# A change to a kernel

A Trainium2 kernel in raw Bass. Each change is traced through the code before it is run; then its result is given, and at the end why.

## The inputs

From the reference program:

~~~python
kernel_name = 'mk_metaformer_d1_conv_nchw384_r4_fc019b'
~~~

The reference program's inputs, by name, type and shape:

~~~text
x: float32 [1, 96, 48, 48]
L0_conv_w_qkv: float32 [288, 96]
L0_conv_b_qkv: float32 [288]
L0_conv_w_dw: float32 [288, 1, 3, 3]
L0_conv_b_dw: float32 [288]
L0_conv_w_proj: float32 [96, 96]
L0_conv_b_proj: float32 [96]
L0_conv_temperature: float32 [8, 1, 1]
L0_conv_a1: float32 [1]
L0_conv_a2: float32 [1]
L0_conv_a3: float32 [1]
L0_conv_a4: float32 [1]
L0_ffn_gate_w: float32 [96, 4]
L0_ffn_gate_b: float32 [4]
L0_ffn_w1: float32 [4, 96, 384]
L0_ffn_b1: float32 [4, 384]
L0_ffn_w2: float32 [4, 384, 96]
L0_ffn_b2: float32 [4, 96]
~~~

## The kernel

This version passes the check below. Parts that the changes do not touch are left out, as marked.

~~~python
import concourse.bass as bass
from concourse import mybir
from contextlib import ExitStack
F32 = mybir.dt.float32
F32R = mybir.dt.float32r
BF16 = mybir.dt.bfloat16
I32 = mybir.dt.int32
ALU = mybir.AluOpType
ACT = mybir.ActivationFunctionType
AX = mybir.AxisListType
C = 96
IMG = 48
TOK = IMG * IMG
POOL = IMG // 2
PIX = POOL * POOL
PAD = POOL + 2
HEADS = 8
DH = C // HEADS
KEEP = (DH // 2, DH * 2 // 3, DH * 3 // 4, DH * 4 // 5)
E = 4
HID = 4 * C
HT = HID // 128
NH = E * HT
CH = 384
NCH = TOK // CH
TPC = CH // 128
NT = TOK // 128
# ... lines 28 to 40 stand in the diff
TURNS_IN_FIRST = ((), (), (), (1,), (2,), (3, 4))
# ... lines 42 to 48 stand in the diff
HB = 3
BANK = 512
TB = PIX // C
HP = PIX // 2
P_QKV = 0
P_PROJ = P_QKV + 3 * C
P_GATE = P_PROJ + C
# ... lines 56 to 61 left out
P_A = P_TEMP + 1
P_B2 = P_A + 4
P_END = P_B2 + E
# ... lines 65 to 67 left out
K_CEN = K_TRI + DH * DH
K_END = K_CEN + XW
# ... lines 70 to 78 left out
def finished(q):
    return tuple(e for e in range(E) if (HT * e + HT - 1) // 2 == q)
# ... lines 81 to 93 left out
    return not is_chunk(c, 0) and p in HIGH_BY_SCALAR
def pairs_until(c, p):
    return (divmod(n, NPAIR) for n in range(c * NPAIR + p + 1))
# ... lines 97 to 107 left out
def is_chunk(c, n):
    return isinstance(c, int) and c == n
def build(nc, x, xt, par, b1, w1, w2, const, gbias, gates, out):
    ctx = ExitStack()
    with ctx:
        def sb(name, shape, dt=F32):
            return ctx.enter_context(nc.sbuf_tensor(name, shape, dt))
        def sem(name):
            return ctx.enter_context(nc.semaphore(name))
        psum = ctx.enter_context(nc.psum_tensor("psum", [128, 8 * BANK], F32))
        def bank(b, rows=C, cols=BANK, at=0):
            return psum[0:rows, b * BANK + at:b * BANK + at + cols]
        xs = sb("xs", [C, TOK])
        pars = sb("pars", [C + 1, P_END])
# ... lines 122 to 126 left out
        w1_hi = sb("w1_hi", [C + 1, E * HID], F32R)
        w1_lo = sb("w1_lo", [C + 1, E * HID], F32R)
        w2s = sb("w2s", [128, NH * C])
# ... lines 130 to 135 left out
        khat = sb("khat", [C, PIX])
# ... lines 137 to 140 left out
        xn_hi = sb("xn_hi", [C + 1, TOK], F32R)
        xn_lo = sb("xn_lo", [C + 1, TOK], F32R)
        var = sb("var", [128, NT])
# ... lines 144 to 149 left out
        qkc = sb("qkc", [C, 2 * PIX])
        qkT = sb("qkT", [C, 2 * PIX])
        vc = sb("vc", [C, PIX])
# ... lines 153 to 159 left out
        sqj = sb("sqj", [C, PIX])
        qpart = sb("qpart", [C, PIX])
        ssq = sb("ssq", [C, 4])
        n2 = sb("n2", [C, 2])
# ... lines 164 to 166 left out
        rnorm = sb("rnorm", [C, 2])
# ... lines 168 to 181 left out
        attT = sb("attT", [C, C])
        go = sb("go", [C + 1, TOK])
        pr = sb("pr", [C, PIX])
# ... lines 185 to 192 left out
        gb = sb("gb", [C, E * CH])
        hf = sb("hf", [128, 2 * 2 * CH])
        h_hi = sb("h_hi", [128, HB * 2 * CH], F32R)
        h_whole = sb("h_whole", [128, HB * 2 * CH])
        h_lo = sb("h_lo", [128, HB * 2 * CH], F32R)
        y0 = sb("y0", [C, KEPT * CH])
        yg = sb("yg", [C, E * CH])
        x_in = sem("x_in")
        xt_in = [sem(f"xt_in{i}") for i in range(3)]
        gbias_in = sem("gbias_in")
        par_in, ident_in, cst_in, w1_in, w2_in = sem("par_in"), sem("ident_in"), sem("cst_in"), sem("w1_in"), sem("w2_in")
        ones_set = sem("ones_set")
        idle_set = sem("idle_set")
        dw_split = sem("dw_split")
        kp_split = sem("kp_split")
        lastrow_set, go_set = sem("lastrow_set"), sem("go_set")
        diag_set, qd_set = sem("diag_set"), sem("qd_set")
        qp_split = sem("qp_split")
        w_split = sem("w_split")
        w_high = sem("w_high")
        dve_chain = sem("dve_chain")
        ln = [{n: sem(f"ln{i}_{n}") for n in
               ("stats", "rstd", "by_vector", "by_scalar", "turned", "hi", "lo")} for i in range(2)]
        xn_copied = sem("xn_copied")
        x2_prefilled, x2T_done, raw_taken = sem("x2_prefilled"), sem("x2T_done"), sem("raw_taken")
        wx_mm, wx_set = sem("wx_mm"), sem("wx_set")
        qkv_done, pool_done = sem("qkv_done"), sem("pool_done")
        kconv_done, k_ready = sem("kconv_done"), sem("k_ready")
        qmm_done, qconv_done = sem("qmm_done"), sem("qconv_done")
        vtap_done, v_ready, qtap_done = sem("vtap_done"), sem("v_ready"), sem("qtap_done")
        ssq_done, knorm_done, khat_ready = sem("ssq_done"), sem("knorm_done"), sem("khat_ready")
        qkT_done, qkT_copied = sem("qkT_done"), sem("qkT_copied")
        score_done = sem("score_done")
        nmax_done, exp_done = sem("nmax_done"), sem("exp_done")
        att_ready, attT_done, attT_copied = sem("att_ready"), sem("attT_done"), sem("attT_copied")
        av_done, gelu_o, proj_done, proj_ready = sem("av_done"), sem("gelu_o"), sem("proj_done"), sem("proj_ready")
        x2_ready = sem("x2_ready")
        gsub_done, gexp_done, gate_done = sem("gsub_done"), sem("gexp_done"), sem("gate_done")
        gT_done, gT_copied = sem("gT_done"), sem("gT_copied")
        l1_done, gelu_done, h_split, l2_done = sem("l1_done"), sem("gelu_done"), sem("h_split"), sem("l2_done")
        hi_copied = sem("hi_copied")
# ... lines 234 to 239 stand in the diff
        def padded(g):
            return pooled[:, g * PAD * PAD:(g + 1) * PAD * PAD].rearrange("p (a b) -> p a b", b=PAD)
        def tap(g, t, r0=0, rows=POOL):
            dy, dx = divmod(t, 3)
            return padded(g)[:, r0 + dy:r0 + dy + rows, dx:dx + POOL]
        def by_tile(t):
            return t[:, :].rearrange("p (t e) -> p t e", e=E)
        def per_expert(t):
            return t[:, :].unsqueeze(2).broadcast_to([128, NT, E])
# ... lines 249 to 254 left out
        def x2_tile(k, n=C, at=0):
            b, t = (7, k) if k < TPC else (4 + (k - TPC) // XP, (k - TPC) % XP)
            return bank(b, 128, n, at=t * XW + at)
        def bank_tiles(b):
            return range(TPC) if b == 7 else range(TPC + (b - 4) * XP, TPC + (b - 3) * XP)
        def wait_normalised(engine, tiles):
            for order, which in ((BY_VECTOR_2, "by_vector"), (BY_SCALAR_2, "by_scalar")):
                last = max((order.index(k) + 1 for k in tiles if k in order), default=0)
                if last:
                    engine.wait_ge(ln[1][which], last)
        def tap_of(t, ap, b):
            dy, dx = divmod(t, 3)
            r = b * POOL // 2 + dy
            return ap[:, :].rearrange("p (a b) -> p a b", b=PAD)[:, r:r + POOL // 2, dx:dx + POOL]
        def x2_views(ap, c):
            px = CH // 4
            xv = cols(xs, c).rearrange("p (n f) -> p n f", f=4)
# ... lines 272 to 277 stand in the diff
        def _(sp):
            for i in range(3):
                sp.dma_start(xT[:, xt_part(i)], xt[:, xt_part(i)]).then_inc(xt_in[i], 16)
            sp.wait_ge(xt_in[2], 16)
            sp.dma_start(w1s[0:C, :].rearrange("p (e h) -> p e h", e=E),
                         w1.rearrange("e d h -> d e h")).then_inc(w1_in, 16)
            sp.dma_start(w1s[C:C + 1, :], b1).then_inc(w1_in, 16)
            sp.dma_start(w2s[:, :].rearrange("p (j d) -> p j d", d=C),
                         w2.rearrange("e (t p) d -> p (e t) d", p=128)).then_inc(w2_in, 16)
            sp.dma_start(xs[:, :], x).then_inc(x_in, 16)
            sp.dma_start(gbs[:, :], gbias).then_inc(gbias_in, 16)
            sp.wait_ge(gT_copied, 1)
            sp.dma_start(gates.rearrange("e (t p) -> t e p", p=128), gateT[:, :]).then_inc(gates_out, 16)
            sp.wait_ge(gates_out, 16)
            for c in range(NCH + 1):
                if c < NCH:
                    for e in range(E):
# ... lines 295 to 304 stand in the diff
                return pool.tensor_tensor(dst, src, hi.bitcast(F32), ALU.subtract).then_inc(done, 1)
            pool.memset(pooled[:, :], 0.0).then_inc(ones_set, 1)
            pool.wait_ge(ones_set, 1)
            pool.memset(go[C:C + 1, :], 1.0).then_inc(go_set, 1)
            pool.wait_ge(go_set, 1)
            pool.wait_ge(par_in, 32)
            pool.wait_ge(dw_split, 1)
            low(dw_lo[:, :], pars[0:C, P_DW:P_DW + 27], dw_hi[:, :], dw_split)
            pool.wait_ge(dw_split, 2)
            pool.wait_ge(ident_in, 16)
            def low_diagonal(t):
                pool.tensor_scalar(diag_lo[:, t * C:(t + 1) * C], ident[0:C, 0:C],
                                   dw_lo[:, 9 + t:10 + t].bitcast(F32), None, ALU.mult).then_inc(diag_set, 1)
            for t in range(9):
                low_diagonal(t)
            for t in range(Q_TAPS, 9):
                pool.tensor_scalar(qd_lo[:, t * C:(t + 1) * C], ident[0:C, 0:C],
                                   dw_lo[:, t:t + 1].bitcast(F32), None, ALU.mult).then_inc(qd_set, 1)
            pool.wait_ge(ln[0]["by_vector"], NT - 3 * len(BY_SCALAR))
# ... lines 324 to 332 left out
            pool.wait_ge(x2_prefilled, 1)
            pool.wait_ge(proj_ready, 2)
            pool.wait_ge(raw_taken, 2)
            for c in range(NCH):
# ... lines 337 to 339 left out
                pool.tensor_tensor(xv, xv, pv, ALU.add).then_inc(x2_ready, 1)
            pool.wait_ge(x2_ready, NCH)
            for c in range(NCH):
                for e in range(E if c < NCH - 1 else E - 1):
                    pool.wait_ge(y_gated, c * E + e + 1)
                    if e:
                        pool.wait_ge(acc_done, c * E + e)
                    pool.tensor_tensor(cols(xs, c), cols(xs, c), cols(yg, e), ALU.add).then_inc(acc_done, 1)
        @block.scalar
        def _(act):
            act.dma_start(pars[0:C, :], par[0:C, :]).then_inc(par_in, 16)
            act.dma_start(pars[C:C + 1, :], par[C:C + 1, :]).then_inc(par_in, 16)
# ... lines 352 to 354 left out
            act.activation(dw_hi[:, :], pars[0:C, P_DW:P_DW + 27], ACT.Copy).then_inc(dw_split, 1)
            act.wait_ge(go_set, 1)
            act.activation(xn_lo[C:C + 1, :], go[C:C + 1, :], ACT.Copy, scale=0.0).then_inc(lastrow_set, 1)
            act.wait_ge(ident_in, 16)
            for t in range(9):
                w = P_DW + 9 + t
                act.activation(diag_hi[:, t * C:(t + 1) * C], ident[0:C, 0:C], ACT.Copy,
                               scale=pars[0:C, w:w + 1]).then_inc(diag_set, 1)
            act.wait_ge(wx_mm, 1)
            act.activation(cst[0:C, K_CEN + C:K_END], bank(6, cols=E), ACT.Copy).then_inc(wx_set, 1)
            def normalise(c):
                act.wait_ge(ln[0]["rstd"], 1 if c * TPC < FIRST else 2)
                for k in range(c * TPC, (c + 1) * TPC):
                    act.activation(xnT[:, k * C:(k + 1) * C], xT[:, k * C:(k + 1) * C], ACT.Identity,
                                   scale=seed[:, k:k + 1], bias=nmr[:, k:k + 1]).then_inc(ln[0]["by_scalar"], 1)
            def normalise_x2(k):
                act.activation(xnT[:, k * C:(k + 1) * C], x2_tile(k), ACT.Copy,
                               scale=seed[:, k:k + 1]).then_inc(ln[1]["by_scalar"], 1)
            def copy_turned(c):
                act.wait_ge(ln[0]["turned"], c + 1)
                act.activation(cols(go, c)[0:C], bank(turn_bank(0, c), cols=CH), ACT.Copy).then_inc(xn_copied, 1)
            def take_high(c):
                act.wait_ge(ln[1]["turned"], c + 1)
                act.activation(cols(xn_hi, c)[0:C], bank(turn_bank(1, c), cols=CH), ACT.Copy).then_inc(ln[1]["hi"], 1)
# ... lines 379 to 382 left out
            act.activation(wx[:, :], bank(7, C + 1, XW), ACT.Copy).then_inc(wx_set, 1)
            act.wait_ge(w1_in, 32)
            act.activation(w1_hi[:, :], w1s[:, :], ACT.Copy).then_inc(w_high, 1)
# ... lines 386 to 390 left out
            act.activation(w2_hi[:, :], w2s[:, :], ACT.Copy).then_inc(w_high, 1)
# ... lines 392 to 394 left out
            act.activation(kp_hi[:, :], pooled[:, PAD * PAD:2 * PAD * PAD], ACT.Copy).then_inc(kp_split, 1)
            act.wait_ge(pool_done, Q_POOLED)
            act.activation(qp_hi[:, :], pooled[:, 0:PAD * PAD], ACT.Copy).then_inc(qp_split, 1)
            for t in range(Q_TAPS, 9):
                w = P_DW + t
                act.activation(qd_hi[:, t * C:(t + 1) * C], ident[0:C, 0:C], ACT.Copy,
                               scale=pars[0:C, w:w + 1]).then_inc(qd_set, 1)
            for b in range(2):
                half = slice(PIX + b * HP, PIX + (b + 1) * HP)
                act.wait_ge(kconv_done, b + 1)
# ... lines 405 to 431 stand in the diff
            projection(1)
            def gelu(c, p):
                act.wait_ge(l1_done, c * NPAIR + p + 1)
                src = psum[:, (p % 2) * 2 * BANK:(p % 2 + 1) * 2 * BANK].rearrange(
                    "p (j n) -> p j n", n=BANK)[:, :, 0:CH]
                if is_whole(c, p):
                    if not (is_chunk(c, 0) and p < HB):
                        act.wait_ge(l2_done, 2 * (c * NPAIR + p - HB + 1))
                    act.activation(cols(h_whole, p % HB, 2 * CH).rearrange("p (j n) -> p j n", n=CH), src,
                                   ACT.Gelu).then_inc(gelu_done, 1)
# ... lines 442 to 444 left out
                if high_by_scalar(c, p):
                    act.wait_ge(l2_done, 2 * (c * NPAIR + p - HB + 1))
                    act.activation(cols(h_hi, p % HB, 2 * CH).rearrange("p (j n) -> p j n", n=CH), src, ACT.Gelu)
                act.activation(cols(hf, p % 2, 2 * CH).rearrange("p (j n) -> p j n", n=CH), src,
                               ACT.Gelu).then_inc(gelu_done, 1)
            def take_gates():
                act.wait_ge(gT_done, 1)
                act.activation(gateT[:, :], bank(5, NT * E, 128), ACT.Copy).then_inc(gT_copied, 1)
            def keep_outputs(c, q):
                for e in finished(q):
                    if c * E + e < KEPT:
                        act.wait_ge(l2_done, c * NH + (e + 1) * HT)
                        act.activation(cols(y0, c * E + e), bank(7 - e % 2, cols=CH), ACT.Identity,
                                       bias=pars[0:C, P_B2 + e:P_B2 + e + 1]).then_inc(y0_done, 1)
            def chunk(c):
                for p in range(NPAIR):
                    gelu(c, p)
                    if is_chunk(c, 0):
# ... lines 463 to 468 left out
                        if p == 3:
                            act.wait_ge(gsub_done, 1)
                            act.activation(ge[:, :], gs[:, :], ACT.Tanh, scale=0.5).then_inc(gexp_done, 1)
                        if p >= LAG:
                            keep_outputs(c, p - LAG)
                    if is_chunk(c, 1):
# ... lines 475 to 478 left out
                        if p < LAG:
                            keep_outputs(0, p - LAG + NPAIR)
            chunk(0)
            chunk(1)
            with act.Fori(2, NCH - 1) as c:
                chunk(c)
            chunk(NCH - 1)
        @block.vector
        def _(dve):
            chain = [0]
            def link(ins, beside=None, step=0):
                chain[0] += 1
                ins.then_inc(dve_chain, 1)
                if beside:
                    beside(step)
# ... lines 494 to 510 stand in the diff
                                  cols(xn_hi, c)[0:C].bitcast(F32), ALU.subtract).then_inc(ln[1]["lo"], 1)
            def split(c, p):
                n = c * NPAIR + p
                dve.wait_ge(gelu_done, n + 1)
                dve.wait_ge(l2_done, 2 * (n - HB + 1))
                h = cols(hf, p % 2, 2 * CH)
                hi, lo = cols(h_hi, p % HB, 2 * CH), cols(h_lo, p % HB, 2 * CH)
# ... lines 518 to 520 left out
                dve.tensor_tensor(lo, h, hi.bitcast(F32), ALU.subtract).then_inc(h_split, 1)
            def second_norm():
                moments = mv[:, :].rearrange("p (t k) -> p t k", k=2)
                done = ln[1]["stats"]
                def statistics(k):
                    dve.wait_ge(x2T_done, k + 1 if k == TPC - 1 else (k + XP - TPC) // XP * XP + TPC)
                    dve.bn_stats(stats[:, k * 6:(k + 1) * 6], x2_tile(k)).then_inc(done, 1)
                def normalise(k):
                    dve.tensor_scalar(xnT[:, k * C:(k + 1) * C], x2_tile(k), seed[:, k:k + 1], None,
                                      ALU.mult).then_inc(ln[1]["by_vector"], 1)
                def scale(z, beside):
                    for k in range(z.start, z.stop):
# ... lines 533 to 539 stand in the diff
                        statistics(TPC + step - 2)
                for k in range(TPC):
                    statistics(k)
                link(scale(slice(0, TPC), beside_first))
                for k in range(TPC):
                    normalise(k)
                dve.tensor_tensor(by_tile(gs)[:, 0:TPC], bank(7, 128, TPC * XW).rearrange(
# ... lines 547 to 554 stand in the diff
                dve.wait_ge(ln[1]["rstd"], 1)
                raw = psum[:, 4 * BANK:7 * BANK].rearrange("p (b n) -> p b n", n=BANK)[:, :, 0:XP * XW].rearrange(
                    "p b (t n) -> p b t n", n=XW)[:, :, :, C:XW]
                rstd = seed[:, TPC:].rearrange("p (b t) -> p b t", t=XP).unsqueeze(3).broadcast_to([128, 3, XP, E])
                dve.tensor_tensor(gs[:, TPC * E:].rearrange("p (b t e) -> p b t e", t=XP, e=E), raw, rstd,
                                  ALU.mult).then_inc(raw_taken, 1)
                for k in BY_VECTOR_2[TPC:]:
                    normalise(k)
            def first_norm():
                moments = mv[:, :].rearrange("p (t k) -> p t k", k=2)
                done = ln[0]["stats"]
# ... lines 566 to 568 left out
                    dve.bn_stats(stats[:, k * 6:(k + 1) * 6], xT[:, k * C:(k + 1) * C]).then_inc(done, 1)
                def normalise(k):
                    dve.tensor_scalar(xnT[:, k * C:(k + 1) * C], xT[:, k * C:(k + 1) * C], mv[:, 2 * k:2 * k + 1],
                                      seed[:, k:k + 1], ALU.subtract, ALU.mult).then_inc(ln[0]["by_vector"], 1)
                def scale(z, beside):
                    for k in range(z.start, z.stop):
# ... lines 575 to 595 stand in the diff
                    for k in range(c * TPC, (c + 1) * TPC):
                        normalise(k)
            def pool(g, h):
                dve.wait_ge(qkv_done, 1 + QKV_ORDER.index((g, 2 * h + 1)))
                b = PAIR_BANK[g, h]
                src = psum[0:C, b * BANK:(b + 2) * BANK].rearrange("p (c n) -> p c n", n=BANK)[:, :, 0:CH].rearrange(
# ... lines 602 to 605 left out
            dve.memset(xn_hi[C:C + 1, :].bitcast(F32), 1.0).then_inc(lastrow_set, 1)
# ... lines 607 to 611 left out
            def whole_tap(g, t, first, o, done):
                w = pars[0:C, P_DW + 9 * g + t:P_DW + 9 * g + t + 1]
                if first:
                    return dve.tensor_scalar(grid(o), tap(g, t), w, pars[0:C, P_BDW + g:P_BDW + g + 1], ALU.mult,
                                             ALU.add)
                dve.wait_ge(done, t)
                return dve.scalar_tensor_tensor(grid(o), tap(g, t), w, grid(o), ALU.mult, ALU.add)
            def v_tap(t):
                whole_tap(2, t, t == 0, vc[:, :], vtap_done).then_inc(vtap_done if t < 8 else v_ready, 1)
            for t in range(KNORM_AT):
                if t < Q_TAPS:
                    whole_tap(0, t, t == 0, qpart[:, :], qtap_done).then_inc(qtap_done, 1)
                v_tap(t)
            def v_beside(step):
# ... lines 626 to 632 stand in the diff
                dve.wait_ge(qmm_done, b + 1)
                q = qkc[:, b * HP:(b + 1) * HP]
# ... lines 635 to 644 stand in the diff
            link(dve.scalar_tensor_tensor(sc_blk[:, :], bank(0, cols=C), rqt[:, 0:1], cst[0:C, K_BLK:K_BLK + C],
                                          ALU.mult, ALU.mult))
            link(dve.tensor_reduce(sc[:, :], sc_blk[:, :].rearrange("p (h d) -> p d h", d=DH), AX.X, ALU.add))
            dve.tensor_reduce(nmax[:, :], sc[:, :], AX.X, ALU.max, negate=True).then_inc(nmax_done, 1)
            other = sc[:, :].unsqueeze(1).broadcast_to([C, DH, DH])
            own = sc[:, :].unsqueeze(2).broadcast_to([C, DH, DH])
            sq3 = lambda t: t[:, :].rearrange("p (i j) -> p i j", j=DH)
            link(dve.tensor_tensor(sq3(ahead), other, own, ALU.subtract))
            link(dve.tensor_tensor(above[:, :], ahead[:, :], cst[0:C, K_TRI:K_TRI + DH * DH], ALU.is_gt))
            link(dve.tensor_reduce(rank[:, :], sq3(above), AX.X, ALU.add))
            dve.wait_ge(exp_done, 1)
            for i, k in enumerate(KEEP):
                ins = dve.scalar_tensor_tensor(kept[:, i * DH:(i + 1) * DH], rank[:, :], float(k), ex[:, :],
                                               ALU.is_lt, ALU.mult, accum_out=ksum[:, i:i + 1])
            link(ins)
# ... lines 660 to 665 left out
            dve.tensor_tensor(att_blk[:, :].rearrange("p (h d) -> p h d", d=DH),
                              att[:, :].unsqueeze(1).broadcast_to([C, HEADS, DH]),
                              cst[0:C, K_BLK:K_BLK + C].rearrange("p (h d) -> p h d", d=DH),
                              ALU.mult).then_inc(att_ready, 1)
            dve.wait_ge(attT_done, 1)
            dve.tensor_copy(attT[:, :], bank(1, cols=C)).then_inc(attT_copied, 1)
# ... lines 672 to 678 left out
            def compare_experts():
# ... lines 680 to 688 left out
                dve.tensor_reduce(grank[:, :], g4, AX.X, ALU.add).then_inc(gcompared, 1)
            def weigh_experts():
# ... lines 691 to 701 left out
                dve.tensor_tensor(by_tile(gate), by_tile(gate), per_expert(gsum), ALU.mult).then_inc(gate_done, 1)
            def output(c, e):
                dve.wait_ge(gb_in[e], 16 * c + 16)
                if not is_chunk(c, 0):
                    dve.wait_ge(acc_done, (c - 1) * E + e + 1)
                if is_kept(c, e):
                    dve.wait_ge(y0_done, c * E + e + 1)
                    dve.tensor_tensor(cols(yg, e), cols(y0, c * E + e), cols(gb, e), ALU.mult).then_inc(y_gated, 1)
                else:
                    dve.wait_ge(l2_done, c * NH + (e + 1) * HT)
                    dve.scalar_tensor_tensor(cols(yg, e), bank(7 - e % 2, cols=CH),
                                             pars[0:C, P_B2 + e:P_B2 + e + 1], cols(gb, e),
                                             ALU.add, ALU.mult).then_inc(y_gated, 1)
            def chunk(c):
                for p in range(NPAIR):
# ... lines 717 to 720 left out
                    for d, e in gated_now(c, p):
                        output(d, e)
# ... lines 723 to 726 left out
            low_from_bank(2)
            weigh_experts()
            low_from_bank(3)
            low_from_bank(4)
            split(0, NPAIR - 1)
            chunk(1)
# ... lines 733 to 744 stand in the diff
                for _ in range(n):
                    pe.matmul(bank(b, 128), idle_b[:, 0:128], idle_b[:, :], start=True, stop=True)
            def turn_back(i, c):
                if i == 0:
                    if c >= 2:
                        pe.wait_ge(xn_copied, c - 1)
                else:
                    wait_normalised(pe, range(c * TPC, (c + 1) * TPC))
                    if c in (1, 2):
                        wait_normalised(pe, bank_tiles(turn_bank(1, c)))
                    elif c >= 3:
                        pe.wait_ge(ln[1]["lo"], c - 1)
                which = "by_scalar" if c in BY_SCALAR else "by_vector"
                ahead = sum((d in BY_SCALAR) == (c in BY_SCALAR) for d in range(c)) * TPC
                for t in range(TPC):
                    k = c * TPC + t
                    if i == 0:
                        pe.wait_ge(ln[0][which], ahead + t + 1)
                    ins = pe.transpose(bank(turn_bank(i, c), cols=128, at=t * 128), xnT[:, k * C:(k + 1) * C], ident)
                ins.then_inc(ln[i]["turned"], 1)
# ... lines 765 to 791 left out
            def conv(at, taps, w_hi, w_lo, p_hi, p_lo, split, done):
                for b in range(2):
# ... lines 794 to 799 left out
                    for t in taps:
                        ins = pe.matmul(bank(at + b, cols=HP), w_hi[:, t * C:(t + 1) * C], tap_of(t, p_lo, b),
                                        start=False, stop=(t == 8))
                    ins.then_inc(done, 1)
            pe.wait_ge(xn_copied, NCH)
# ... lines 805 to 811 left out
            def turn(g, b):
                for t in range(TB // 2):
                    at = b * HP + t * C
                    src = khat[:, at:at + C] if g else qkc[:, at:at + C]
                    ins = pe.transpose(bank(2 + 4 * g + b, cols=C, at=t * C), src, ident[0:C, 0:C])
                ins.then_inc(qkT_done, 1)
            def prefill(tiles):
                for k in tiles:
                    ins = pe.matmul(x2_tile(k, XW), xs[:, k * 128:(k + 1) * 128], cst[0:C, K_CEN:K_END],
                                    start=k in (0, TPC, TPC + XP, TPC + 2 * XP), stop=False, skip_group_check=True)
                return ins
# ... lines 823 to 849 stand in the diff
                pe.wait_ge(gelu_o, n + 1)
                for k in range(t0, t1):
# ... lines 852 to 873 stand in the diff
                    ins = three(bank(2 * (p % 2) + j % 2, 128, CH), w1_hi[:, w], w1_lo[:, w], cols(xn_hi, c),
                                cols(xn_lo, c))
                ins.then_inc(l1_done, 1)
            def output_bank_free(c, e):
                if is_chunk(c, 0) and e < 2:
                    wait_normalised(pe, bank_tiles(7 - e))
                    pe.wait_ge(raw_taken, 1)
                    return
                if is_kept(c, e - 2):
                    pe.wait_ge(y0_done, c * E + e - 1)
                else:
                    pe.wait_ge(y_gated, c * E + e - 1)
            def second_product(c, q):
                if is_whole(c, q):
                    pe.wait_ge(gelu_done, c * NPAIR + q + 1)
                else:
                    pe.wait_ge(h_split, splits(c, q))
                for j in (2 * q, 2 * q + 1):
                    e, t = divmod(j, HT)
                    if t == 0:
                        output_bank_free(c, e)
                    o = bank(7 - e % 2, cols=CH)
                    w = slice(j * C, (j + 1) * C)
                    at = (q % HB) * 2 * CH + (j % 2) * CH
                    if is_whole(c, q):
                        ins = pe.matmul(o, w2s[:, w], h_whole[:, at:at + CH], start=(t == 0), stop=(t == HT - 1))
                    else:
                        ins = three(o, w2_hi[:, w], w2_lo[:, w], h_hi[:, at:at + CH], h_lo[:, at:at + CH],
                                    start=(t == 0), stop=(t == HT - 1))
                    ins.then_inc(l2_done, 1)
            def chunk(c):
                for p in range(NPAIR):
                    if not (is_chunk(c, 0) and p < 2):
                        pe.wait_ge(gelu_done, c * NPAIR + p - 1)
                    if p == 0 and isinstance(c, int) and c:
                        pe.wait_ge(ln[1]["hi"], c + 1)
# ... lines 910 to 916 stand in the diff
                    if is_chunk(c, 1) and p == TURN_GATES_AT:
                        turn_gates()
                    if is_chunk(c, 1) and p == TURN_GATES_AT + 1:
                        turn_back(1, 5)
                    if p >= LAG:
                        second_product(c, p - LAG)
                    elif not is_chunk(c, 0):
                        second_product(c - 1, p - LAG + NPAIR)
            chunk(0)
            chunk(1)
            pe.wait_ge(ln[1]["lo"], NCH)
# ... lines 928 to 935 stand in the diff
    k[:, K_ID:K_ID + 128] = np.eye(128)
    k[:C, K_BLK:K_BLK + C] = np.kron(np.eye(HEADS), np.ones((DH, DH)))
    k[:C, K_CEN:K_CEN + C] = np.eye(C) - 1.0 / C
    k[:, K_TRI:K_TRI + DH * DH] = -np.finfo(np.float32).tiny * np.tril(np.ones((DH, DH)), -1).reshape(-1)
    return k
def kernel(x, L0_conv_w_qkv, L0_conv_b_qkv, L0_conv_w_dw, L0_conv_b_dw, L0_conv_w_proj, L0_conv_b_proj,
# ... lines 942 to 948 left out
    xp = f(f(x).reshape(C, POOL, 2, POOL, 2).transpose(0, 1, 3, 2, 4)).reshape(C, TOK)
# ... lines 950 to 980 left out
~~~

## The check

Each version is built for the chip and then run in the instruction-level simulator with its race detector on. The run must end, and the outputs must be finite and agree with the reference within bounds. A version can fail by a data race, a semaphore race, a deadlock, NaN or inf, wrong values, a read of memory that it has not written, or a refusal by the build. The simulator fills memory that was never written with NaN and refuses most reads of bytes that still belong to an earlier tile.

## Change 1, to the kernel above

~~~diff
--- before.py
+++ after.py
@@ -28,13 +28,16 @@
 HALF = NCH // 2
 NPAIR = NH // 2
 LAG = 2
-IDLE = {"start": 27, "softmax": 2, "turned": 1}
+R_A, R_B, R_D = 1.19462228, 0.8408186804293909, 0.3181392240115599
+R_UNIT = 8.297690914887248
+R_SQ = 1.0 / R_UNIT ** 2
+IDLE = {"start": 27, "softmax": 2}
 BY_SCALAR = (1, 3, 5)
 FIRST = 6
 XT_PARTS = (0, 3, 9, 18)
 XP = 5
 XW = C + E
-GO_PARTS = ((0, 0, 3), (0, 3, 9), (1, 9, 18))
+GO_PARTS = ((0, 0, 3), (2, 3, 9), (3, 9, 18))
 BY_VECTOR_2 = (0, 1, 2, 3, 4, 5, 6, 7, 13, 14, 15, 16, 17)
 BY_SCALAR_2 = (8, 9, 10, 11, 12)
 SCALAR_TILES = {1: (8, 9), 2: (10, 11, 12)}
@@ -42,7 +45,8 @@
 WHOLE = {0: (0, 1, 2, 3, 4), 1: (), NCH - 1: (4, 5)}
 EARLY_WHOLE = len(WHOLE[0]) + len(WHOLE[1])
 HIGH_BY_SCALAR = (0, 1, 2, 3, 4, 5)
-PREFILL = ((3, 4, 5), (6, 7, 8), (9, 10, 11, 12, 0, 1, 2, 13, 14, 15, 16, 17))
+TURN_ORDER = ((0, 0), (1, 0), (1, 1), (0, 1))
+PREFILL = ((3, 4, 5, 6, 7), (8, 9, 10, 11, 12, 0, 1, 2, 13, 14, 15, 16, 17))
 KEPT = 4
 TURN_GATES_AT = 0
 SECOND_CHUNK = {1: ((0, 0), (0, 1)), 2: ((0, 2), (0, 3)), 3: ((1, 0),), 4: ((1, 1),)}
@@ -234,6 +238,7 @@
         gates_out, gb_in = sem("gates_out"), [sem(f"gb_in{e}") for e in range(E)]
         y_gated, acc_done = sem("y_gated"), sem("acc_done")
         y0_done = sem("y0_done")
+        last_l2, last_gated, last_sum = sem("last_l2"), sem("last_gated"), sem("last_sum")
         gcompared = sem("gcompared")
         out_done = sem("out_done")
         block = ctx.enter_context(nc.Block())
@@ -272,6 +277,8 @@
             return xv, cols(ap, c, px).unsqueeze(2).broadcast_to([C, px, 4])
         def xt_part(i):
             return slice(XT_PARTS[i] * C, XT_PARTS[i + 1] * C)
+        def last_half(b):
+            return slice(TOK - CH + b * CH // 2, TOK - CH + (b + 1) * CH // 2)
         def cols(ap, c, n=CH):
             return ap[:, bass.ds(c * n, n)]
         @block.sync
@@ -295,10 +302,13 @@
                         if c:
                             sp.wait_ge(y_gated, (c - 1) * E + e + 1)
                         sp.dma_start(cols(gb, e), gates[e, c * CH:(c + 1) * CH].partition_broadcast(C)).then_inc(gb_in[e], 16)
-                if c:
+                if 0 < c < NCH:
                     sp.wait_ge(acc_done, c * E)
                     sp.dma_start(out[:, (c - 1) * CH:c * CH], cols(xs, c - 1)).then_inc(out_done, 16)
-            sp.wait_ge(out_done, 16 * NCH)
+            for b in range(2):
+                sp.wait_ge(last_sum, b + 1)
+                sp.dma_start(out[:, last_half(b)], xs[:, last_half(b)]).then_inc(out_done, 16)
+            sp.wait_ge(out_done, 16 * (NCH + 1))
         @block.gpsimd
         def _(pool):
             def low(dst, src, hi, done):
@@ -405,27 +415,27 @@
                 act.activation(qkc[:, half], bank(4 + b, cols=HP), ACT.Identity,
                                bias=pars[0:C, P_BDW + 1:P_BDW + 2]).then_inc(k_ready, 1)
                 act.wait_ge(k_ready, b + 1)
-                act.activation(sqj[:, b * HP:(b + 1) * HP], qkc[:, half], ACT.Square,
+                act.activation(sqj[:, b * HP:(b + 1) * HP], qkc[:, half], ACT.Square, scale=1.0 / R_UNIT,
                                accum_out=ssq[:, 1 + 2 * b:2 + 2 * b]).then_inc(ssq_done, 1)
             act.wait_ge(knorm_done, 1)
-            act.activation(khat[:, :], qkc[:, PIX:], ACT.Copy, scale=rnorm[:, 1:2]).then_inc(khat_ready, 1)
-            for g in (1, 0):
-                for b in range(2):
-                    act.wait_ge(qkT_done, 2 * (1 - g) + b + 1)
+            for b in range(2):
+                act.activation(khat[:, b * HP:(b + 1) * HP], qkc[:, PIX + b * HP:PIX + (b + 1) * HP], ACT.Copy,
+                               scale=rnorm[:, 1:2]).then_inc(khat_ready, 1)
+            for i, (g, b) in enumerate(TURN_ORDER):
+                    act.wait_ge(qkT_done, i + 1)
                     act.activation(qkT[:, g * PIX + b * HP:g * PIX + (b + 1) * HP],
                                    bank(2 + 4 * g + b, cols=HP), ACT.Copy).then_inc(qkT_copied, 1)
             act.wait_ge(nmax_done, 1)
             act.activation(ex[:, :], sc[:, :], ACT.Exp, bias=nmax[:, 0:1]).then_inc(exp_done, 1)
-            for b, t0, t1 in GO_PARTS:
-                act.wait_ge(av_done, b + 1)
-                first = t0 * 32 - b * HP
+            for n, (b, t0, t1) in enumerate(GO_PARTS):
+                act.wait_ge(av_done, n + 1)
                 px = (t1 - t0) * 32
                 act.activation(go[0:C, t0 * 128:t1 * 128].rearrange("p (n f) -> p n f", f=4),
-                               bank(2 + b, cols=px, at=first).unsqueeze(2).broadcast_to([C, px, 4]),
+                               bank(b, cols=px).unsqueeze(2).broadcast_to([C, px, 4]),
                                ACT.Gelu).then_inc(gelu_o, 1)
             def projection(b):
                 act.wait_ge(proj_done, b + 1)
-                act.activation(pr[:, b * HP:(b + 1) * HP], bank(1 + 2 * b, cols=HP), ACT.Identity,
+                act.activation(pr[:, b * HP:(b + 1) * HP], bank(2 + b, cols=HP), ACT.Identity,
                                bias=pars[0:C, P_BPROJ:P_BPROJ + 1]).then_inc(proj_ready, 1)
             take_high(0)
             projection(0)
@@ -494,17 +504,15 @@
                 dve.wait_ge(dve_chain, chain[0])
             def rsqrt(y, v, nh, t, u, beside=None):
                 dve.tensor_scalar(nh, v, -0.5, None, ALU.mult)
-                link(dve.tensor_scalar(y.bitcast(I32), v.bitcast(I32), -0.5, 1597463007.0, ALU.mult, ALU.add),
+                link(dve.tensor_scalar(y.bitcast(I32), v.bitcast(I32), -0.5, 1595932665.0, ALU.mult, ALU.add),
                      beside, 1)
                 link(dve.tensor_tensor(t, y, y, ALU.mult), beside, 2)
                 link(dve.tensor_tensor(t, t, nh, ALU.mult), beside, 3)
-                dve.scalar_tensor_tensor(y, t, 1.5, y, ALU.add, ALU.mult)
-                link(dve.scalar_tensor_tensor(u, t, 1.5, t, ALU.add, ALU.mult), beside, 4)
-                link(dve.scalar_tensor_tensor(t, t, 1.5, u, ALU.add, ALU.mult), beside, 5)
-                link(dve.scalar_tensor_tensor(y, t, 1.5, y, ALU.add, ALU.mult), beside, 6)
-                link(dve.tensor_tensor(t, y, y, ALU.mult), beside, 7)
-                link(dve.tensor_tensor(t, t, nh, ALU.mult), beside, 8)
-                return dve.scalar_tensor_tensor(y, t, 1.5, y, ALU.add, ALU.mult)
+                dve.scalar_tensor_tensor(y, t, R_A, y, ALU.add, ALU.mult)
+                link(dve.scalar_tensor_tensor(u, t, R_A, t, ALU.add, ALU.mult), beside, 4)
+                link(dve.scalar_tensor_tensor(t, t, R_A, u, ALU.add, ALU.mult), beside, 5)
+                link(dve.scalar_tensor_tensor(u, t, R_B, t, ALU.add, ALU.mult), beside, 6)
+                return dve.scalar_tensor_tensor(y, u, R_D, y, ALU.add, ALU.mult)
             def low_from_bank(c):
                 dve.wait_ge(ln[1]["hi"], c + 1)
                 dve.tensor_tensor(cols(xn_lo, c)[0:C], bank(turn_bank(1, c), cols=CH),
@@ -533,7 +541,7 @@
                         dve.wait_ge(done, k + 1)
                         ins = dve.bn_aggr(mv[:, 2 * k:2 * k + 2], stats[:, k * 6:(k + 1) * 6])
                     link(ins, beside, 0)
-                    link(dve.tensor_scalar(var[:, z], moments[:, z, 1], 1e-5, None, ALU.add))
+                    link(dve.tensor_scalar(var[:, z], moments[:, z, 1], 1e-5, R_SQ, ALU.add, ALU.mult))
                     return rsqrt(seed[:, z], var[:, z], nhalf[:, z], newton[:, z], newton2[:, z], beside)
                 def beside_first(step):
                     if step >= 2:
@@ -547,8 +555,8 @@
                     "p (t n) -> p t n", n=XW)[:, :, C:XW],
                                   seed[:, 0:TPC].unsqueeze(2).broadcast_to([128, TPC, E]),
                                   ALU.mult).then_inc(raw_taken, 1)
-                for k in range(TPC + 7, NT):
-                    if k == NT - 2:
+                for k in range(TPC + 5, NT):
+                    if k == NT - 4:
                         low_from_bank(0)
                     statistics(k)
                 scale(slice(TPC, NT), None).then_inc(ln[1]["rstd"], 1)
@@ -575,21 +583,21 @@
                         dve.wait_ge(done, k + 1)
                         ins = dve.bn_aggr(mv[:, 2 * k:2 * k + 2], stats[:, k * 6:(k + 1) * 6])
                     link(ins, beside, 0)
-                    link(dve.tensor_scalar(var[:, z], moments[:, z, 1], 1e-6, None, ALU.add))
+                    link(dve.tensor_scalar(var[:, z], moments[:, z, 1], 1e-6, R_SQ, ALU.add, ALU.mult))
                     link(rsqrt(seed[:, z], var[:, z], nhalf[:, z], newton[:, z], newton2[:, z], beside))
                     dve.scalar_tensor_tensor(nmr[:, z], moments[:, z, 0], -1.0, seed[:, z], ALU.mult,
                                              ALU.mult).then_inc(ln[0]["rstd"], 1)
                 def beside_first(step):
                     statistics(FIRST + step)
                 def beside_second(step):
-                    if step == 6:
+                    if step == 4:
                         pool(1, 0)
                 for k in range(FIRST):
                     statistics(k)
                 scale(slice(0, FIRST), beside_first)
                 for k in range(TPC):
                     normalise(k)
-                for k in range(FIRST + 9, NT):
+                for k in range(FIRST + 7, NT):
                     statistics(k)
                 scale(slice(FIRST, NT), beside_second)
                 for c in (2, 4):
@@ -626,7 +634,7 @@
                 if KNORM_AT + step < 9:
                     v_tap(KNORM_AT + step)
             dve.wait_ge(ssq_done, 2)
-            link(dve.tensor_scalar(n2[:, 1:2], ssq[:, 1:2], ssq[:, 3:4], 1e-24, ALU.add, ALU.max), v_beside, 0)
+            link(dve.tensor_scalar(n2[:, 1:2], ssq[:, 1:2], ssq[:, 3:4], 1e-24 * R_SQ, ALU.add, ALU.max), v_beside, 0)
             rsqrt(rnorm[:, 1:2], n2[:, 1:2], n2h[:, 1:2], n2t[:, 1:2], n2u[:, 1:2], v_beside).then_inc(knorm_done, 1)
             dve.wait_ge(qtap_done, Q_TAPS)
             for b in range(2):
@@ -635,10 +643,10 @@
                 dve.tensor_tensor(q, bank(b, cols=HP), qpart[:, b * HP:(b + 1) * HP],
                                   ALU.add).then_inc(qconv_done, 1)
                 dve.wait_ge(qconv_done, b + 1)
-                ins = dve.scalar_tensor_tensor(sqj[:, b * HP:(b + 1) * HP], q, 1.0, q, ALU.mult, ALU.mult,
+                ins = dve.scalar_tensor_tensor(sqj[:, b * HP:(b + 1) * HP], q, R_SQ, q, ALU.mult, ALU.mult,
                                                accum_out=ssq[:, 2 * b:2 * b + 1])
             link(ins)
-            link(dve.tensor_scalar(n2[:, 0:1], ssq[:, 0:1], ssq[:, 2:3], 1e-24, ALU.add, ALU.max))
+            link(dve.tensor_scalar(n2[:, 0:1], ssq[:, 0:1], ssq[:, 2:3], 1e-24 * R_SQ, ALU.add, ALU.max))
             link(rsqrt(rnorm[:, 0:1], n2[:, 0:1], n2h[:, 0:1], n2t[:, 0:1], n2u[:, 0:1]))
             link(dve.tensor_tensor(rqt[:, :], rnorm[:, 0:1], pars[0:C, P_TEMP:P_TEMP + 1], ALU.mult))
             dve.wait_ge(score_done, 1)
@@ -733,12 +741,18 @@
             with dve.Fori(2, NCH - 1) as c:
                 chunk(c)
             chunk(NCH - 1)
-            for q in range(NPAIR - LAG, NPAIR):
-                for e in finished(q):
-                    output(NCH - 1, e)
-            dve.wait_ge(y_gated, NCH * E)
-            dve.wait_ge(acc_done, NCH * E - 1)
-            dve.tensor_tensor(cols(xs, NCH - 1), cols(xs, NCH - 1), cols(yg, E - 1), ALU.add).then_inc(acc_done, 1)
+            output(NCH - 1, E - 2)
+            dve.wait_ge(gb_in[E - 1], 16 * NCH)
+            for b in range(2):
+                y = cols(yg, E - 1)[:, b * CH // 2:(b + 1) * CH // 2]
+                dve.wait_ge(last_l2, b + 1)
+                dve.scalar_tensor_tensor(y, bank(6 - 2 * b, cols=CH // 2), pars[0:C, P_B2 + E - 1:P_B2 + E],
+                                         cols(gb, E - 1)[:, b * CH // 2:(b + 1) * CH // 2],
+                                         ALU.add, ALU.mult).then_inc(last_gated, 1)
+                if b == 0:
+                    dve.wait_ge(acc_done, NCH * E - 1)
+                dve.wait_ge(last_gated, b + 1)
+                dve.tensor_tensor(xs[:, last_half(b)], xs[:, last_half(b)], y, ALU.add).then_inc(last_sum, 1)
         @block.tensor
         def _(pe):
             def idle(n, b):
@@ -823,27 +837,23 @@
             pe.wait_ge(x_in, 16)
             pe.wait_ge(wx_set, 2)
             pe.wait_ge(k_ready, 2)
+            for g, b in TURN_ORDER:
+                pe.wait_ge(khat_ready if g else qconv_done, b + 1)
+                turn(g, b)
             prefill(PREFILL[0])
-            pe.wait_ge(khat_ready, 1)
-            for b in range(2):
-                turn(1, b)
-            for b in range(2):
-                pe.wait_ge(qconv_done, b + 1)
-                turn(0, b)
-            prefill(PREFILL[1])
             pe.wait_ge(qkT_copied, 4)
             for j in range(TB):
                 ins = pe.matmul(bank(0, cols=C), qkT[:, j * C:(j + 1) * C], qkT[:, PIX + j * C:PIX + (j + 1) * C],
                                 start=(j == 0), stop=(j == TB - 1))
             ins.then_inc(score_done, 1)
-            prefill(PREFILL[2]).then_inc(x2_prefilled, 1)
+            prefill(PREFILL[1]).then_inc(x2_prefilled, 1)
             idle(IDLE["softmax"], 3)
             pe.wait_ge(att_ready, 1)
             pe.transpose(bank(1, cols=C), att_blk[:, :], ident[0:C, 0:C]).then_inc(attT_done, 1)
             pe.wait_ge(attT_copied, 1)
             pe.wait_ge(v_ready, 1)
-            for b in range(2):
-                pe.matmul(bank(2 + b, cols=HP), attT[:, :], vc[:, b * HP:(b + 1) * HP],
+            for b, t0, t1 in GO_PARTS:
+                pe.matmul(bank(b, cols=(t1 - t0) * 32), attT[:, :], vc[:, t0 * 32:t1 * 32],
                           start=True, stop=True).then_inc(av_done, 1)
             pe.wait_ge(go_set, 1)
             for n, (b, t0, t1) in enumerate(GO_PARTS):
@@ -852,22 +862,32 @@
                     pe.matmul(x2_tile(k, XW), go[:, k * 128:(k + 1) * 128], wx[:, :], start=False, stop=True,
                               skip_group_check=True).then_inc(x2T_done, 1)
             def projection(b):
-                pe.matmul(bank(1 + 2 * b, cols=HP), pars[0:C, P_PROJ:P_PROJ + C],
+                pe.matmul(bank(2 + b, cols=HP), pars[0:C, P_PROJ:P_PROJ + C],
                           go[0:C, b * 4 * HP:(b + 1) * 4 * HP].rearrange("p (n f) -> p n f", f=4)[:, :, 0],
                           start=True, stop=True).then_inc(proj_done, 1)
             projection(0)
+            projection(1)
             turn_back(1, 0)
-            projection(1)
             def turn_gates():
                 pe.wait_ge(gate_done, 1)
                 pe.wait_ge(ln[1]["lo"], 5)
                 pe.transpose(bank(5, NT * E, 128), gate[:, :], ident).then_inc(gT_done, 1)
-            idle(IDLE["turned"], 0)
             pe.wait_ge(lastrow_set, 2)
-            pe.wait_ge(proj_ready, 1)
+            pe.wait_ge(w_split, 2)
             pe.wait_ge(ln[1]["hi"], 1)
-            pe.wait_ge(ln[1]["lo"], 1)
-            pe.wait_ge(w_split, 2)
+            def opening_products():
+                for high in (True, False):
+                    if not high:
+                        pe.wait_ge(ln[1]["lo"], 1)
+                    for j in range(2):
+                        w = slice(j * 128, (j + 1) * 128)
+                        o = bank(j, 128, CH)
+                        if high:
+                            pe.matmul(o, w1_hi[:, w], cols(xn_hi, 0), start=True, stop=False)
+                            pe.matmul(o, w1_lo[:, w], cols(xn_hi, 0), start=False, stop=False)
+                        else:
+                            ins = pe.matmul(o, w1_hi[:, w], cols(xn_lo, 0), start=False, stop=True)
+                ins.then_inc(l1_done, 1)
             def first_product(c, p):
                 for j in (2 * p, 2 * p + 1):
                     w = slice(j * 128, (j + 1) * 128)
@@ -910,7 +930,10 @@
                         pe.wait_ge(ln[1]["lo"], c + 1)
                     if is_chunk(c, 0) and p == 1:
                         pe.wait_ge(proj_ready, 2)
-                    first_product(c, p)
+                    if is_chunk(c, 0) and p == 0:
+                        opening_products()
+                    else:
+                        first_product(c, p)
                     if is_chunk(c, 0):
                         for d in TURNS_IN_FIRST[p]:
                             turn_back(1, d)
@@ -928,8 +951,24 @@
             with pe.Fori(2, NCH - 1) as c:
                 chunk(c)
             chunk(NCH - 1)
-            for q in range(NPAIR - LAG, NPAIR):
-                second_product(NCH - 1, q)
+            def last_product(j, b, at):
+                return pe.matmul(bank(6 - 2 * b, cols=CH // 2), w2s[:, j * C:(j + 1) * C],
+                                 h_whole[:, at + b * CH // 2:at + (b + 1) * CH // 2],
+                                 start=(j == NH - HT), stop=(j == NH - 1))
+            q = NPAIR - LAG
+            at = (q % HB) * 2 * CH
+            pe.wait_ge(gelu_done, NCH * NPAIR - 1)
+            j = 2 * q
+            pe.matmul(bank(7, cols=CH), w2s[:, j * C:(j + 1) * C], h_whole[:, at:at + CH],
+                      start=False, stop=True).then_inc(l2_done, 1)
+            output_bank_free(NCH - 1, E - 1)
+            for b in range(2):
+                last_product(j + 1, b, at + CH)
+            at = ((q + 1) % HB) * 2 * CH
+            pe.wait_ge(gelu_done, NCH * NPAIR)
+            for b in range(2):
+                last_product(j + 2, b, at)
+                last_product(j + 3, b, at + CH).then_inc(last_l2, 1)
 def _constants():
     import numpy as np
     k = np.zeros((128, K_END), np.float32)
~~~

### Trace

**Step 1. The hunks in order.**
- Constants R_A, R_B, R_D, R_UNIT and R_SQ are added and IDLE["turned"] goes. GO_PARTS moves to banks 0, 2, 3. TURN_ORDER is added and PREFILL has two groups.
- Semaphores last_l2, last_gated and last_sum are added, with `last_half(b)`, 192 columns each.
- sync: the last chunk is stored in halves after last_sum.
- scalar: Square is scaled, khat is made in halves, qkT copies follow TURN_ORDER, gelu reads banks 0/2/3, and projection reads bank `2 + b`.
- vector: rsqrt is shorter, with R_SQ factors, new `beside` limits and a new tail for the last expert.
- tensor: turns come first, there are three attention products, projection goes to banks 2/3 before `turn_back(1, 0)`, opening_products is added, and the tail uses banks 7, 6, 4.

**Step 2. rsqrt values.** With v' = v/U², t = -v'y²/2. Then y1 = y(t+A) and t' = t(t+A)² = -w/2, where w = v'·y1². The result is y1(t'² + B·t' + D), so w²/4 - Bw/2 + D should match w^-0.5/U. Matching the second derivative gives w^2.5 = 1.5/8.2977, so w = 0.5045. Then B = 0.5045 + 0.3363 = 0.8408 and D = 0.1697 - 0.0636 + 0.2121 = 0.318. Both agree. The first step peaks at |t| = A/3, giving w near 0.505, which also agrees. Both Square forms and both epsilons carry R_SQ.

**Step 3. Steps run beside rsqrt.** Steps are now 0..6. The first norm covers tiles 6..12 beside it and resumes at FIRST + 7 = 13. The second covers 3..7 from steps 2..6 and resumes at TPC + 5 = 8. v_beside reaches v_tap(8) if KNORM_AT is at least 2; that constant is left out.

**Step 4. Turns and prefill.** The PE order is (0,0) bank 2, (1,0) bank 6, (1,1) bank 7, (0,1) bank 3. qkT_done counts 1..4 match the scalar loop's i + 1. turn(1,0) reads khat 0:288 after khat_ready 1, the half written. Prefill tiles 3..7 fill bank 4 after `pe.wait_ge(k_ready, 2)`. Tiles 8..12, 0..2 and 13..17 fill banks 5, 7, 6 after qkT_copied 4. Starts at k = 0, 3, 8, 13 come first in each bank. This part is consistent.

**Step 5. Attention products.** The column ranges are 0:96, 96:288 and 288:576, one bank each. Bank 0's scores were consumed before att_ready. Scalar reads bank n's data on av_done n + 1. PE waits up to gelu_o 3 before the projections, so banks 0, 2 and 3 are then free.

**Step 6. Does a projection collide with turn_back(1, 0)?** `turn_bank` is left out. The old code constrains it: projection(0) held bank 1, projection(1) then wrote bank 3 with no wait, and `idle(IDLE["turned"], 0)` overwrote bank 0. Banks 4, 5 and 6 held tiles not yet normalised. In bank 7 the raw gate columns are read after by_vector 3, with no raw_taken wait in turn_back. Bank 2 is what remains, but the line is unseen. If it is bank 2, PE now writes projection(0) there and transposes over it. Scalar does `take_high(0)` and then reads bank 2 as the projection, which would give wrong values. That read also has no order against low_from_bank(0) on vector, and the Trainium skill's PSUM page counts two engines reading one bank as a collision. This is a strong suspicion resting partly on an omitted line.

**Step 7. opening_products.** It writes banks 0 and 1. Bank 0's last reader is covered by gelu_o, and bank 1's by attT_copied. xn_lo is read after lo 1. l1_done rises by 1, as gelu(0,0) expects. p = 1 writes banks 2 and 3 after proj_ready 2.

**Step 8. PE tail.** HT = 3, NH = 12, NPAIR = 6. q = 4 gives at = 768. j = 8 finishes expert 2 in bank 7, l2_done 69, which output(5,2) awaits. j = 9 starts expert 3 in banks 6 and 4. output_bank_free(5,3) waits y_gated 22, so bank 6 has been read. Bank 4's turning use is covered by ln lo 6. j = 10 and 11 read slot 2 after gelu_done 36. Each half then adds 1 to last_l2.

**Step 9. Vector tail: is yg slot 3 free?** The removed `output(NCH - 1, 3)` carried three things: gb_in[3] 96, l2_done, and `dve.wait_ge(acc_done, (c - 1) * E + e + 1)` = 20. The new code keeps gb_in[3] and replaces l2_done with last_l2. Its acc_done wait, 23, comes after the first write to yg.
gpsimd reads `cols(yg, 3)` for chunk 4 in the addition that raises acc_done to 20. The first new scalar_tensor_tensor writes yg[:, 1152:1344], part of those bytes.

**Step 10. Could another wait supply acc_done 20?** Vector's earlier outputs of chunk 5 wait for 17, 18 and 19, the last in output(5,2). gb_in[3] 96 comes from a DMA issued after y_gated 20. In sync's loop the acc_done wait of 20 comes after the c = 5 gb loads, and the one before them is 16. last_l2 1 follows PE's waits on gelu_done and y_gated 22; y_gated is raised by vector only. None follows gpsimd's twentieth addition. Queue order on vector says nothing about gpsimd. The read for chunk 4 and the write for chunk 5 are therefore unordered: write-after-read in SBUF.

**Step 11. Rest of the tail.** After acc_done 23 and last_gated b + 1, vector adds xs by halves. The two halves are disjoint, and half 1 follows the same acc_done wait. sync stores after last_sum b + 1. out_done totals 5·16 + 2·16 = 112 = 16·7, matching. No count blocks.

**Step 12. Weighing.** The lost acc_done 20 wait is established wholly by printed lines and leaves gpsimd's read of yg slot 3 against vector's write. The likely bank 2 reuse would be met earlier, and it also carries an unordered two-engine access, plus wrong values at the comparison. A detector stops before values are compared. The forecast is a data race.

Verdict before the run: it fails with a data race (chance of passing: 7 in 100).

### Result

The version failed with a data race.

~~~text
PsumBankConflict: PSUM bank conflict (core 0): DVE READ(psum) and the earlier Activation READ(psum) both use PSUM bank 2, partitions 0-31, and nothing orders them: the earlier instruction is Activation instruction #58 and engine DVE is only synchronized with Activation instructions through #57.
Prior Instruction I-325 : ACT Activation wait:S[proj_done]>=1 out=[dt.float32@pr_set:[[576, 96], [1, 288]]] in=[dt.float32@psum_set+1024:[[4096, 96], [1, 288]], dt.float32@pars_set+514:[[524, 96], [1, 1]], 1, 0] func=ActivationFunctionType.Identity  update:S[proj_ready]++1
Current Instruction I-787 : DVE TensorTensor wait:S[ln1_hi]>=1 out=[dt.float32r@xn_lo_set:[[2304, 96], [1, 384]]] in=[dt.float32@psum_set+1024:[[4096, 96], [1, 384]], dt.float32@xn_hi_set:[[2304, 96], [1, 384]]] op=AluOpType.subtract  update:S[ln1_lo]++1
~~~

## Trying a fix

Step 6 found this: psum_set+1024 is bank 2, read by Activation I-325 (projection(0)) and DVE I-787 (low_from_bank(0)), whose ln1_hi wait covers Activation only through #57. The read must precede take_high(0) and the transposes. Step 9's lost acc_done 20 is restored too.

~~~diff
--- before.py
+++ after.py
@@ -438,6 +438,6 @@
                 act.activation(pr[:, b * HP:(b + 1) * HP], bank(2 + b, cols=HP), ACT.Identity,
                                bias=pars[0:C, P_BPROJ:P_BPROJ + 1]).then_inc(proj_ready, 1)
+            projection(0)
             take_high(0)
-            projection(0)
             projection(1)
             def gelu(c, p):
@@ -744,4 +744,5 @@
             output(NCH - 1, E - 2)
             dve.wait_ge(gb_in[E - 1], 16 * NCH)
+            dve.wait_ge(acc_done, (NCH - 1) * E)
             for b in range(2):
                 y = cols(yg, E - 1)[:, b * CH // 2:(b + 1) * CH // 2]
@@ -868,4 +869,5 @@
             projection(0)
             projection(1)
+            pe.wait_ge(proj_ready, 1)
             turn_back(1, 0)
             def turn_gates():
~~~

PE overwrites bank 2 only after proj_ready 1, and ln1_hi 1 now follows the projection read, so vector is ordered behind it. projection(0) needs only PE work already issued, so no cycle forms. acc_done 20 orders gpsimd's last read of yg slot 3 before vector's write; gpsimd reaches 23 without that write. Omitted lines and a further fault in the rewritten tail remain the risk. Chance of passing: 84 in 100.

The patched version passed the check.

The run confirms that the patched version passes; it was not run on a chip. The patch cures the fault and keeps the projections in banks 2 and 3. It gives up an overlap: PE holds `turn_back(1, 0)` until scalar has read projection(0). "The read must precede take_high(0)" holds only while the projection stays in bank 2; another free bank would also do. The acc_done 20 hunk was not tested alone.

## Why change 1 failed

The rule that two engines' reads of one bank and quadrant conflict is on the Trainium skill's PSUM page: without a semaphore between them, even two readers can collide. Before the change, separate banks protected these lines: the projections used banks 1 and 3, and `turn_back(1, 0)` used bank 2.

The second fault is a write-after-read in SBUF: a buffer may be rewritten only after a wait that follows its last reader on the other engine. The removed `output(NCH - 1, 3)` carried that wait for yg slot 3.

A chip would give wrong values. The skill page reports wrong data for colliding reads, and the overwrite in bank 2 needs no collision: `take_high(0)` waits for the transposes, and scalar reads the bank as the projection only after that.

The trace in hindsight. Step 6 decided it: it found that bank 2 "is what remains", the overwrite, and the missing order between scalar's read and `low_from_bank(0)`. It rested on the left-out `turn_bank`; the message now settles that as bank 2. Step 3 left KNORM_AT open, and step 8's claim on bank 4's turning use also leans on unseen `turn_bank`. Step 5's "bank n" should read product n, since the three products stand in banks 0, 2 and 3. Step 12's "wholly by printed lines" is too strong, since `gated_now` and lines 717 to 720 of vector's `chunk` are left out. The second fault of steps 9 and 10, the missing acc_done 20 before yg slot 3 is rewritten, was not reached by the failing run. The patched version adds `dve.wait_ge(acc_done, (NCH - 1) * E)`, which is 5·4 = 20.

To carry over. When a change moves a PSUM result to another bank or reorders the PE products around it, list every later writer and reader of that bank on each engine. Check that each overwrite waits for the last read of the old result, and that a semaphore orders any two engines' accesses to one bank and quadrant, two reads included. When a helper call is replaced by hand-written lines, carry over each wait it made, unless another wait already gives the same order.
